# A change to a kernel

A Trainium2 kernel in raw Bass. Each change is traced through the code before it is run; then its result is given, and at the end why.

## The inputs

From the reference program:

~~~python
kernel_name = 'mk_vit_tower_cls_d1_tok_img1024_r4_e984e3'
~~~

The reference program's inputs, by name, type and shape:

~~~text
x: float32 [32, 3, 96, 96]
cls_tok: float32 [1, 1, 256]
L0_tok_W: float32 [256, 768]
L0_tok_b: float32 [256]
L0_tok_class_token: float32 [1, 1, 256]
L0_tok_pos_embedding: float32 [1, 37, 256]
L0_attn_wq_lat: float32 [256, 64]
L0_attn_wk_lat: float32 [256, 64]
L0_attn_wv_lat: float32 [256, 64]
L0_attn_wq_heads: float32 [64, 256]
L0_attn_wk_heads: float32 [64, 256]
L0_attn_wv_heads: float32 [64, 256]
L0_attn_w_proj: float32 [256, 256]
L0_attn_b_proj: float32 [256]
L0_ffn_Win: float32 [256, 64]
L0_ffn_bin_: float32 [64]
L0_ffn_W1: float32 [64, 16]
L0_ffn_b1: float32 [64, 16]
L0_ffn_W2: float32 [64, 16]
L0_ffn_b2: float32 [64]
L0_ffn_Wout: float32 [64, 256]
L0_ffn_bout: float32 [256]
~~~

## The kernel

This version passes the check below. Parts that the changes do not touch are left out, as marked.

~~~python
from contextlib import ExitStack
import concourse.bass as bass
from concourse import mybir
F32 = mybir.dt.float32
BF16 = mybir.dt.bfloat16
ALU = mybir.AluOpType
ACT = mybir.ActivationFunctionType
AX_X = mybir.AxisListType.X
IMAGES = 32
PATCH = 16
GRID = 6
NP = GRID * GRID
T = NP + 2
D = 256
DC = D // 128
KIN = 3 * PATCH * PATCH
KC = KIN // 128
LAT = 64
HEADS = 16
HD = D // HEADS
STRIPS = HEADS // 2
ROWS = 4
M = 64
INNER = 16
KH = INNER // 2
QB = 4
NQ = IMAGES // QB
QT = QB * T
WARM = 11
HALF = QT // 2
S3 = 3
CH = [(0, 3), (3, 3), (6, 2)]
VW = HD + 1
EPS = 1e-5
SCALE = float(HD) ** -0.5
SMALL = {"ident": 128, "causal": T, "parity": 2, "side": 2, "block": STRIPS, "tok_bias": DC, "cls2": 2 * DC,
         "pos0": DC, "pos": DC * NP, "bproj": DC, "bout": DC, "fbin": 1, "fw1": KH, "fb1": KH, "fw2": KH, "fb2": 1}
ATT_W = {"wlat": DC * 3 * LAT, "wqk_heads": D, "wv_heads": D}
FFN_W = {"wproj": DC * D, "win": DC * 2 * M, "wout": D}
def columns(fields, name):
    names = list(fields)
    start = sum(fields[n] for n in names[:names.index(name)])
    return slice(start, start + fields[name])
def build(nc, xT, wT, small_in, att_w_in, ffn_w_in, out):
    with ExitStack() as ctx:
        def sb(name, shape, dt=F32):
            return ctx.enter_context(nc.sbuf_tensor(name, shape, dt))
        def ps(name, shape):
            return ctx.enter_context(nc.psum_tensor(name, shape, F32))
        def sem(name):
            return ctx.enter_context(nc.semaphore(name))
# ... lines 52 to 58 left out
        side = small[:, columns(SMALL, "side")]
# ... lines 60 to 67 left out
        fw1, fb1 = small[:, columns(SMALL, "fw1")], small[:, columns(SMALL, "fb1")]
        fw2, fb2 = small[:, columns(SMALL, "fw2")], small[:, columns(SMALL, "fb2")]
# ... lines 70 to 94 left out
        Kz = sb("Kz", [128, DC, QB, 2, T])
# ... lines 96 to 98 left out
        P = sb("P", [HALF, QB, STRIPS, T])
        PT = sb("PT", [S3 * T, QB, len(CH), 2 * T])
        rsum = sb("rsum", [64 + T, 2, STRIPS * 2])
        y = sb("y", [64 + T, 2, D])
        yT = sb("yT", [128, DC, QB, T])
        h2T = sb("h2T", [128, DC, QT])
        h2_bias = sb("h2_bias", [128, NQ, DC, QT])
        st2 = sb("st2", [HALF, 2, 6])
        mv2 = sb("mv2", [HALF, 2, 2])
        ve2 = sb("ve2", [HALF, 2])
        rstd2 = sb("rstd2", [HALF, 2])
        xn2 = sb("xn2", [HALF, 2, D])
        xn2T = sb("xn2T", [128, DC, QT])
        s = sb("s", [128, QT])
        hid = sb("hid", [128, KH, QT])
        hidw = sb("hidw", [128, KH + 1, QT])
        g = sb("g", [128, QT])
        o = sb("o", [128, DC, QT])
        bank = ps("bank", [128, 8, 512])
        def halves_in(n, width=QT):
            return bank[:, n, 0:DC * width].rearrange("p (c n) -> p c n", c=DC)
        def tiles_in(n):
            return bank[0:HALF, n, :].rearrange("p (t d) -> p t d", t=2)
        def PT_in(n):
            return bank[0:S3 * T, n, 0:2 * len(CH) * 2 * T].rearrange("p (b j n) -> p b j n", b=2, j=len(CH))
        def v_in(n):
            return bank[0:S3 * T, n, :].rearrange("p (b d) -> p b d", b=2)
        def s_in(n):
            return bank[:, n, 0:QT]
        hT1_ps, hT2_ps, h1_ps = halves_in(5, QB * NP), halves_in(0, QB * NP), tiles_in(1)
        scores = bank[0:HALF, 0:ROWS, 0:QB * 2 * T].rearrange("p r (n k) -> p r n k", k=T)
# ... lines 130 to 136 left out
        v_ps = [v_in(6), v_in(7)]
        yT_ps = [bank[:, u, 0:DC * 2 * T].rearrange("p (c t n) -> p c t n", c=DC, t=2) for u in range(2)]
        xnT_ps = halves_in(3)
        q_ps, k_ps = halves_in(4), halves_in(5)
# ... lines 141 to 149 left out
        psum_clear, set_dve, set_pool = sem("psum_clear"), sem("set_dve"), sem("set_pool")
# ... lines 151 to 156 left out
        V_done, V_copied, V_kept = sem("V_done"), sem("V_copied"), sem("V_kept")
        Q_done, Q_kept = sem("Q_done"), sem("Q_kept")
        K_done, K_kept = sem("K_done"), sem("K_kept")
        S_done, max_done, sub_done, exp_done = sem("S_done"), sem("max_done"), sem("sub_done"), sem("exp_done")
        PT_done, PT_kept = sem("PT_done"), sem("PT_kept")
        y_done, rsum_done, y_made = sem("y_done"), sem("rsum_done"), sem("y_made")
        yT_done, yT_kept = sem("yT_done"), sem("yT_kept")
        proj_done, h2T_made, h2_done = sem("proj_done"), sem("h2T_made"), sem("h2_done")
        h_bias_made, h2_bias_made = sem("h_bias_made"), sem("h2_bias_made")
        st2_done, mv2_done, ve2_done, rstd2_done, xn2_made = (
            sem("st2_done"), sem("mv2_done"), sem("ve2_done"), sem("rstd2_done"), sem("xn2_made"))
        xn2T_done, xn2T_kept = sem("xn2T_done"), sem("xn2T_kept")
        s_done, s_kept = sem("s_done"), sem("s_kept")
        hid_made = sem("hid_made")
        affine_made = sem("affine_made")
        hidw_made, g_made = sem("hidw_made"), sem("g_made")
        o_done, o_made, o_out = sem("o_done"), sem("o_made"), sem("o_out")
        x_v = xT.rearrange("q p n -> q p n")
        SET_H = 1 + DC + 2
        SET_DVE = SET_H + 3
        blk = ctx.enter_context(nc.Block())
        def again(n):
            return not isinstance(n, int) or n >= 1
        def steps(eng, step):
            step(0, lambda n: 0 <= n < NQ)
            step(1, lambda n: 0 <= n < NQ)
            with eng.Fori(2, NQ - 2) as q:
                step(q, lambda n: True)
        LAST4, LAST3, LAST2, LAST = NQ - 4, NQ - 3, NQ - 2, NQ - 1
        @blk.sync
        def _(sp):
            sp.dma_start(x_sb[:].rearrange("p k n -> p (k n)"), x_v[0]).then_inc(x_in, 16)
            sp.dma_start(small[:], small_in).then_inc(small_in_sem, 16)
            sp.dma_start(x1_sb[:].rearrange("p k n -> p (k n)"), x_v[1]).then_inc(x1_in, 16)
            sp.dma_start(ffn_w[:], ffn_w_in).then_inc(ffn_w_sem, 16)
            sp.sem_inc(o_out, 16)
            def load(q):
                if isinstance(q, int) and q == 2:
                    sp.wait_ge(hT_done, 2)
                else:
                    sp.wait_ge(hT_done, 2 * q)
                sp.dma_start(x_sb[:].rearrange("p k n -> p (k n)"),
                             x_v[bass.ds(q, 1)].rearrange("a p n -> (a p) n")).then_inc(x_in, 16)
            def store(q):
                sp.wait_ge(o_made, q + 1)
                sp.dma_start(out[bass.ds(q, 1)].rearrange("a p n -> (a p) n"),
                             o[:].rearrange("p c n -> p (c n)")).then_inc(o_out, 16)
            def step(q, have):
                if not isinstance(q, int) or q > 0:
                    load(q + 2)
                if have(q - 2):
                    store(q - 2)
            load(2)
            steps(sp, step)
            for q in (LAST4, LAST3, LAST2, LAST):
                store(q)
            sp.wait_ge(o_out, 16 * (NQ + 1))
        @blk.gpsimd
        def _(pool):
            pool.memset(minus_half[:], -0.5).then_inc(set_pool, 1)
            pool.memset(Vbd[:], 0.0).then_inc(set_pool, 1)
            pool.wait_ge(set_pool, 2)
            pool.wait_ge(small_in_sem, 16)
            for b in range(QB):
                pool.tensor_copy(Vbd[:, b, :, :, HD], block.unsqueeze(2).to_broadcast([S3 * T, STRIPS, 2]))\
                    .then_inc(set_pool, 1)
            def rstd(ve, r, ready, done, n):
                pool.wait_ge(ready, n + 1)
                pool.tensor_tensor(r[:], ve[:], minus_half[:], ALU.pow).then_inc(done, 1)
            def weigh_hidden(q, part):
                rows = slice(part * KH // 2, (part + 1) * KH // 2)
                pool.wait_ge(hid_made, 2 * q + part + 1)
                if again(q) and part == 0:
                    pool.wait_ge(g_made, q)
                pool.tensor_tensor(hidw[:, rows, :], hid[:, rows, :],
                                   fw2[:, rows].unsqueeze(2).to_broadcast([128, KH // 2, QT]), ALU.mult).then_inc(hidw_made, 1)
            def spread_v(q, first_quad=False):
                if not first_quad:
                    pool.wait_ge(y_done, 2 * q)
                for i in range(2):
                    pool.wait_ge(V_copied, 2 * q + i + 1)
                    for b in (2 * i, 2 * i + 1):
                        last = pool.tensor_tensor(
                            Vbd[:, b, :, :, 0:HD], Vc[:, b, :].rearrange("p (s a d) -> p s a d", s=STRIPS, a=2),
                            block.unsqueeze(2).unsqueeze(3).to_broadcast([S3 * T, STRIPS, 2, HD]), ALU.mult)
                last.then_inc(V_kept, 1)
            def add_bproj(q):
                pool.wait_ge(hT_kept, 2 * q + 2)
                pool.tensor_tensor(h_bias[:, bass.ds(q, 1), :, :].rearrange("p a c n -> p (a c) n"),
                                   hT[:].rearrange("p c b t -> p c (b t)"),
                                   bproj.unsqueeze(2).to_broadcast([128, DC, QT]), ALU.add).then_inc(h_bias_made, 1)
            def add_bout(q):
                pool.wait_ge(h2T_made, q + 1)
                pool.tensor_tensor(h2_bias[:, bass.ds(q, 1), :, :].rearrange("p a c n -> p (a c) n"), h2T[:],
                                   boutb.unsqueeze(2).to_broadcast([128, DC, QT]), ALU.add).then_inc(h2_bias_made, 1)
            def rstd1_of(q):
                rstd(ve1, rstd1, ve1_done, rstd1_done, q)
# ... lines 254 to 257 left out
            def step(q, have):
                if have(q + 2):
                    rstd1_of(q + 2)
                    add_bproj(q + 2)
                if have(q - 1):
                    weigh_hidden(q - 1, 0)
                if have(q + 1):
                    spread_v(q + 1)
                rstd(ve2, rstd2, ve2_done, rstd2_done, q)
                add_bout(q)
                if have(q - 1):
                    weigh_hidden(q - 1, 1)
            steps(pool, step)
            weigh_hidden(LAST3, 0)
            spread_v(LAST)
            weigh_hidden(LAST3, 1)
            rstd(ve2, rstd2, ve2_done, rstd2_done, LAST2)
            add_bout(LAST2)
            rstd(ve2, rstd2, ve2_done, rstd2_done, LAST)
            add_bout(LAST)
            weigh_hidden(LAST2, 0)
            weigh_hidden(LAST2, 1)
            weigh_hidden(LAST, 0)
        @blk.scalar
        def _(act):
            for c in range(DC):
                act.dma_start(w_tok[:, c], wT[c]).then_inc(w_tok_in[c], 16)
            act.dma_start(att_w[:], att_w_in).then_inc(att_w_sem, 16)
            act.wait_ge(set_pool, 1)
            act.activation(warm[:], minus_half[0:1, 0:1], ACT.Exp).then_inc(warm_done, 1)
            act.wait_ge(small_in_sem, 16)
            def keep_xnT(q):
                act.wait_ge(xnT_done, q + 1)
                act.activation(xnT[:], xnT_ps, ACT.Copy).then_inc(xnT_kept, 1)
            def keep_lat(q):
                act.wait_ge(lat_done, q + 1)
                if again(q):
                    act.wait_ge(K_done, q)
                    act.wait_ge(V_done, 2 * q)
                act.activation(lat_qk[:], lqk_ps, ACT.Copy).then_inc(lat_kept, 1)
                act.activation(lat_v[:], lv_ps.unsqueeze(2).to_broadcast([LAT, QB, S3, T]), ACT.Copy).then_inc(lat_kept, 1)
            def copy_v(q, i, src):
                if again(q) and i == 0:
                    act.wait_ge(V_kept, q)
                act.wait_ge(V_done, 2 * q + i + 1)
                act.activation(Vc[:, 2 * i:2 * i + 2, :], src, ACT.Copy).then_inc(V_copied, 1)
            def keep_q(q):
                act.wait_ge(Q_done, q + 1)
                if again(q):
                    act.wait_ge(S_done, ROWS * q)
                for a in range(2):
                    act.activation(Qm[:, :, :, a, :].rearrange("p c b t -> p (c b) t"),
                                   q_ps.rearrange("p c (b t) -> p (c b) t", t=T), ACT.Copy,
                                   scale=parity[:, a:a + 1]).then_inc(Q_kept, 1)
            def keep_k(q, src=k_ps):
                act.wait_ge(K_done, q + 1)
                for a in range(2):
                    act.activation(Kz[:, :, :, a, :].rearrange("p c b t -> p (c b) t"),
                                   src.rearrange("p c (b t) -> p (c b) t", t=T), ACT.Copy,
                                   scale=side[:, a:a + 1]).then_inc(K_kept, 1)
            def exponentials(q, r):
                act.wait_ge(sub_done, ROWS * q + r + 1)
                Pr = P[:, :, 2 * r:2 * r + 2, :]
                act.activation(Pr, Pr, ACT.Exp, scale=SCALE).then_inc(exp_done, 1)
            def keep_PT(q, src=PT_ps):
                if again(q):
                    act.wait_ge(y_done, 2 * q)
                for i in range(2):
                    act.wait_ge(PT_done, 2 * q + i + 1)
                    act.activation(PT[:, 2 * i:2 * i + 2, :, :], src[i], ACT.Copy).then_inc(PT_kept, 1)
            def keep_yT(q):
                act.wait_ge(yT_done, q + 1)
                for u in range(2):
                    act.activation(yT[:].rearrange("p c (t u) n -> p c t u n", u=2)[:, :, :, u, :],
                                   yT_ps[u], ACT.Copy).then_inc(yT_kept, 1)
            def keep_xn2T(q, src=xn2T_ps):
                act.wait_ge(xn2T_done, q + 1)
                act.activation(xn2T[:], src, ACT.Copy).then_inc(xn2T_kept, 1)
            def keep_s(q, src=s_ps):
                act.wait_ge(s_done, q + 1)
                if again(q):
                    act.wait_ge(hid_made, 2 * q)
                act.activation(s[:], src, ACT.Identity, bias=fbin[:, 0:1]).then_inc(s_kept, 1)
            def hidden(q, part):
                if part == 0:
                    act.wait_ge(s_kept, q + 1)
                    if again(q):
                        act.wait_ge(hidw_made, 2 * q)
                for k in range(part * KH // 2, (part + 1) * KH // 2):
                    last = act.activation(hid[:, k, :], s[:], ACT.Relu, bias=fb1[:, k:k + 1], scale=fw1[:, k:k + 1])
                last.then_inc(hid_made, 1)
            keep_xnT(0)
            keep_lat(0)
            keep_q(0)
            keep_xnT(1)
            for i in range(2):
                copy_v(0, i, v_ps[i])
            keep_lat(1)
            def step(q, have):
                for r in range(ROWS):
                    exponentials(q, r)
                keep_PT(q)
                if have(q - 1):
                    keep_xn2T(q - 1)
                    keep_s(q - 1)
                    hidden(q - 1, 0)
                if have(q + 1):
                    for i in range(2):
                        copy_v(q + 1, i, v_ps[i])
                keep_yT(q)
                if have(q + 2):
                    keep_xnT(q + 2)
                if have(q + 1):
                    keep_q(q + 1)
                    keep_k(q + 1)
                if have(q - 1):
                    hidden(q - 1, 1)
                if have(q + 2):
                    keep_lat(q + 2)
            steps(act, step)
            exponentials(LAST2, 0)
            keep_q(LAST)
            exponentials(LAST2, 1)
            keep_k(LAST, src=halves_in(7))
            exponentials(LAST2, 2)
            exponentials(LAST2, 3)
            copy_v(LAST, 0, v_in(6))
            keep_PT(LAST2, src=[PT_in(4), PT_in(7)])
            keep_xn2T(LAST3)
            for r in range(ROWS):
                exponentials(LAST, r)
            keep_s(LAST3, src=s_in(7))
            copy_v(LAST, 1, v_in(6))
            hidden(LAST3, 0)
            keep_yT(LAST2)
            keep_PT(LAST, src=[PT_in(3), PT_in(7)])
            hidden(LAST3, 1)
            keep_yT(LAST)
            keep_xn2T(LAST2, src=halves_in(3))
            keep_s(LAST2, src=s_in(7))
            hidden(LAST2, 0)
            keep_xn2T(LAST, src=halves_in(0))
            hidden(LAST2, 1)
            keep_s(LAST, src=s_in(2))
            hidden(LAST, 0)
        @blk.vector
        def _(dve):
            dve.memset(warm_in[:], 0.0).then_inc(warm_set, 1)
            dve.memset(bank[:, 0:2, :], 0.0).then_inc(psum_clear, 1)
            dve.memset(bank[:, 3:5, DC * QT:], 0.0).then_inc(psum_clear, 1)
            dve.memset(rsum[:], 1.0).then_inc(set_dve, 1)
            dve.wait_ge(small_in_sem, 16)
            for c in range(DC):
                dve.tensor_scalar(posb[:, c, :], pos[:, c, :], tok_bias[:, c:c + 1], None, ALU.add).then_inc(set_dve, 1)
            dve.tensor_copy(hT[:, :, :, 0], cls2[:, :, 0].unsqueeze(2).to_broadcast([128, DC, QB])).then_inc(set_dve, 1)
            dve.tensor_tensor(hT[:, :, :, 1], cls2[:, :, 1].unsqueeze(2).to_broadcast([128, DC, QB]),
                              pos0.unsqueeze(2).to_broadcast([128, DC, QB]), ALU.add).then_inc(set_dve, 1)
            dve.wait_ge(set_dve, SET_H)
            def keep_hT(q, src=hT_ps):
                dve.wait_ge(hT_done, 2 * q + 2)
                if again(q):
                    dve.wait_ge(h_done, q)
                    dve.wait_ge(h_bias_made, q)
                for c in range(DC):
                    dve.tensor_tensor(hT[:, c, :, 2:T], src[:, c, :].rearrange("p (b n) -> p b n", b=QB),
                                      posb[:, c, :].unsqueeze(1).to_broadcast([128, QB, NP]), ALU.add).then_inc(hT_kept, 1)
            def stats(src, st, mv, ve, st_done, mv_done, ve_done, n, ready):
                dve.wait_ge(ready, n + 1)
                for t in range(2):
                    dve.bn_stats(st[:, t, :], src[:, t, :]).then_inc(st_done, 1)
                dve.wait_ge(st_done, 2 * n + 2)
                dve.nop(nofuse=True)
                for t in range(2):
                    dve.bn_aggr(mv[:, t, :], st[:, t, :]).then_inc(mv_done, 1)
                dve.wait_ge(mv_done, 2 * n + 2)
                dve.tensor_scalar(ve[:], mv[:, :, 1], EPS, None, ALU.add).then_inc(ve_done, 1)
            def normalize(src, mv, r, dst, r_done, made, n, free):
                dve.wait_ge(r_done, n + 1)
                if again(n):
                    dve.wait_ge(free, n)
                for t in range(2):
                    dve.tensor_scalar(dst[:, t, :], src[:, t, :], mv[:, t, 0:1], r[:, t:t + 1],
                                      ALU.subtract, ALU.mult).then_inc(made, 1)
            def stats1(q, src=h_ps):
                stats(src, st1, mv1, ve1, st1_done, mv1_done, ve1_done, q, h_done)
            def normalize1(q, src=h_ps):
                normalize(src, mv1, rstd1, xn, rstd1_done, xn_made, q, xnT_done)
            def stats2(q, src=h2_ps):
                stats(src, st2, mv2, ve2, st2_done, mv2_done, ve2_done, q, h2_done)
            def normalize2(q, src=h2_ps):
                normalize(src, mv2, rstd2, xn2, rstd2_done, xn2_made, q, xn2T_done)
            def softmax(q):
                if again(q):
                    dve.wait_ge(PT_done, 2 * q)
                def row_max(r):
                    dve.wait_ge(S_done, ROWS * q + r + 1)
                    dve.tensor_reduce(smax[:, r, :], scores[:, r, :, :], AX_X, ALU.max).then_inc(max_done, 1)
                def subtract(r):
                    dve.wait_ge(max_done, ROWS * q + r + 1)
                    dve.tensor_tensor(P[:, :, 2 * r:2 * r + 2, :],
                                      scores[:, r, :, :].rearrange("p (b a) k -> p b a k", b=QB),
                                      smax[:, r, :].rearrange("p (b a) -> p b a", b=QB).unsqueeze(3)
                                      .to_broadcast([HALF, QB, 2, T]), ALU.subtract).then_inc(sub_done, 1)
                row_max(0)
                for r in range(1, ROWS):
                    row_max(r)
                    subtract(r - 1)
                subtract(ROWS - 1)
            def weighted_values(q):
                for t in range(2):
                    dve.wait_ge(y_done, 2 * q + t + 1)
                    for u in range(2):
                        rows = slice(64 * u, 64 * u + T)
                        last = dve.reciprocal(rsum[rows, t, :].rearrange("p (s a) -> p s a", a=2), y_ps[t][rows, :, :, HD])
                    last.then_inc(rsum_done, 1)
                if again(q):
                    dve.wait_ge(yT_done, q)
                for t in range(2):
                    dve.wait_ge(rsum_done, 2 * q + t + 1)
                    dve.tensor_tensor(y[:, t, :].rearrange("p (s a d) -> p s a d", s=STRIPS, a=2),
                                      y_ps[t][:, :, :, 0:HD],
                                      rsum[:, t, :].rearrange("p (s a) -> p s a", a=2).unsqueeze(3)
                                      .to_broadcast([64 + T, STRIPS, 2, HD]), ALU.mult).then_inc(y_made, 1)
            def residual2(q):
                dve.wait_ge(proj_done, q + 1)
                dve.wait_ge(h_bias_made, q + 1)
                if again(q):
                    dve.wait_ge(h2_done, q)
                    dve.wait_ge(h2_bias_made, q)
                dve.tensor_tensor(h2T[:], proj_ps, h_bias[:, bass.ds(q, 1), :, :].rearrange("p a c n -> p (a c) n"),
                                  ALU.add).then_inc(h2T_made, 1)
            def sum_hidden(q):
                dve.wait_ge(hidw_made, 2 * q + 2)
                if again(q):
                    dve.wait_ge(o_done, q)
                dve.tensor_reduce(g[:], hidw[:].rearrange("p k n -> p n k"), AX_X, ALU.add).then_inc(g_made, 1)
            def result(q, src=o_ps):
                dve.wait_ge(o_done, q + 1)
                dve.wait_ge(h2_bias_made, q + 1)
                dve.wait_ge(o_out, 16 * (q + 1))
                dve.tensor_tensor(o[:], src, h2_bias[:, bass.ds(q, 1), :, :].rearrange("p a c n -> p (a c) n"),
                                  ALU.add).then_inc(o_made, 1)
            keep_hT(0)
            dve.tensor_copy(ident_bf[:], ident[0:HALF, 0:HALF]).then_inc(set_dve, 1)
            dve.tensor_copy(causal_bf[:], causal.unsqueeze(1).to_broadcast([HALF, QB * 2, T])).then_inc(set_dve, 1)
            dve.tensor_copy(hidw[:, KH, :], fb2.to_broadcast([128, QT])).then_inc(set_dve, 1)
            stats1(0)
            keep_hT(1, hT1_ps)
            normalize1(0)
            stats1(1, h1_ps)
            normalize1(1, h1_ps)
            keep_hT(2, hT2_ps)
            dve.wait_ge(K_done, 1)
            for a in range(2):
                dve.tensor_scalar(Kz[:, :, :, a, :].rearrange("p c b t -> p (c b) t"),
                                  k_ps.rearrange("p c (b t) -> p (c b) t", t=T), side[:, a:a + 1], None,
                                  ALU.mult).then_inc(K_kept, 1)
            def step(q, have):
                softmax(q)
                if have(q - 1):
                    normalize2(q - 1)
                    keep_hT(q + 2)
                if have(q + 2):
                    stats1(q + 2)
                weighted_values(q)
                if have(q + 2):
                    normalize1(q + 2)
                if have(q - 2):
                    sum_hidden(q - 2)
                    result(q - 2)
                residual2(q)
                stats2(q)
            def hidden_and_weigh(q):
                dve.wait_ge(s_kept, q + 1)
                dve.wait_ge(hidw_made, 2 * q)
                for k in range(KH // 2, KH):
                    dve.tensor_scalar(hid[:, k, :], s[:], fw1[:, k:k + 1], fb1[:, k:k + 1],
                                      ALU.mult, ALU.add).then_inc(affine_made, 1)
                dve.wait_ge(affine_made, KH // 2)
                rows = slice(KH // 2, KH)
                dve.scalar_tensor_tensor(hidw[:, rows, :], hid[:, rows, :], 0.0,
                                         fw2[:, rows].unsqueeze(2).to_broadcast([128, KH // 2, QT]),
                                         ALU.max, ALU.mult).then_inc(hidw_made, 1)
            steps(dve, step)
            softmax(LAST2)
            normalize2(LAST3)
            sum_hidden(LAST4)
            softmax(LAST)
            weighted_values(LAST2)
            result(LAST4)
            residual2(LAST2)
            weighted_values(LAST)
            stats2(LAST2, src=tiles_in(2))
            residual2(LAST)
            normalize2(LAST2, src=tiles_in(2))
            stats2(LAST)
            sum_hidden(LAST3)
            normalize2(LAST)
            result(LAST3, src=halves_in(4))
            sum_hidden(LAST2)
            hidden_and_weigh(LAST)
            result(LAST2, src=halves_in(1))
            sum_hidden(LAST)
            result(LAST, src=halves_in(6))
        @blk.tensor
        def _(pe):
            mm = pe.matmul
            pe.wait_ge(warm_set, 1)
            for _ in range(WARM):
                mm(bank[:, 7, :], warm_in[:, 0:128], warm_in[:], start=True, stop=True)
            def patches(q, c, src=x_sb, dst=hT_ps, ks=range(KC)):
                for k in ks:
                    last = mm(dst[:, c, :], w_tok[:, c, k, :], src[:, k, :], start=(k == 0), stop=(k == KC - 1))
                if KC - 1 in ks:
                    last.then_inc(hT_done, 1)
            def token_major(q, dst=h_ps):
                pe.wait_ge(hT_kept, 2 * q + 2)
                for t in range(2):
                    for c in range(DC):
                        last = pe.transpose(dst[:, t, c * 128:(c + 1) * 128],
                                            hT[:, c, 2 * t:2 * t + 2, :].rearrange("p b t -> p (b t)"), ident[:])
                last.then_inc(h_done, 1)
            def xn_transposes(q):
                for t in range(2):
                    pe.wait_ge(xn_made, 2 * q + t + 1)
                    for c in range(DC):
                        last = pe.transpose(xnT_ps[:, c, t * HALF:(t + 1) * HALF], xn[:, t, c * 128:(c + 1) * 128],
                                            ident[0:HALF, 0:HALF])
                last.then_inc(xnT_done, 1)
            def latents(q):
                pe.wait_ge(xnT_kept, q + 1)
                for c in range(DC):
                    mm(lqk_ps, wlat[:, c, 0:2 * LAT], xnT[:, c, :], start=(c == 0), stop=(c == DC - 1))
                for c in range(DC):
                    last = mm(lv_ps.rearrange("p b t -> p (b t)"), wlat[:, c, 2 * LAT:3 * LAT], xnT[:, c, :],
                              start=(c == 0), stop=(c == DC - 1))
                last.then_inc(lat_done, 1)
            def values(q, i, dst):
                pe.wait_ge(lat_kept, 2 * q + 2)
                for b in range(2):
                    last = mm(dst[:, b, :], lat_v[:, 2 * i + b, :, :].rearrange("p s t -> p (s t)"), wvh[:],
                              start=True, stop=True)
                last.then_inc(V_done, 1)
            def queries_keys(q, k_dst=k_ps):
                pe.wait_ge(lat_kept, 2 * q + 2)
                for c in range(DC):
                    last = mm(q_ps[:, c, :], wqk_heads[0:LAT, c * 128:(c + 1) * 128],
                              lat_qk[0:LAT, :], start=True, stop=True)
                last.then_inc(Q_done, 1)
                for c in range(DC):
                    last = mm(k_dst[:, c, :], wqk_heads[LAT:128, c * 128:(c + 1) * 128],
                              lat_qk[LAT:128, :], start=True, stop=True)
                last.then_inc(K_done, 1)
            def all_scores(q):
                pe.wait_ge(Q_kept, 2 * q + 2)
                pe.wait_ge(K_kept, 2 * q + 2)
                for r in range(ROWS):
                    mm(scores[:, r, :, :].rearrange("p n k -> p (n k)"), ident_bf[:],
                       causal_bf[:].rearrange("p n k -> p (n k)"), start=True, stop=False, skip_group_check=True)
                for c in range(DC):
                    for b in range(QB):
                        for half in range(2):
                            r = 2 * c + half
                            rows = slice(64 * half, 64 * half + 64)
                            last = mm(scores[:, r, 2 * b:2 * b + 2, :].rearrange("p a k -> p (a k)"),
                                      Qm[rows, c, b, :, :].rearrange("p a t -> p (a t)"),
                                      Kz[rows, c, b, :, :].rearrange("p a t -> p (a t)"),
                                      start=False, stop=(b == QB - 1), skip_group_check=True)
                            if b == QB - 1:
                                last.then_inc(S_done, 1)
            def p_transposes(q, dst=PT_ps):
                pe.wait_ge(exp_done, ROWS * (q + 1))
                for i in range(2):
                    for b in range(2):
                        for j, (s0, n) in enumerate(CH):
                            last = pe.transpose(dst[i][0:n * T, b, j, :],
                                                P[:, 2 * i + b, s0:s0 + n, :].rearrange("p s k -> p (s k)"),
                                                ident[0:HALF, 0:HALF])
                    last.then_inc(PT_done, 1)
            def attend(q, t):
                if t == 0:
                    pe.wait_ge(V_kept, q + 1)
                pe.wait_ge(PT_kept, 2 * q + t + 1)
                for j, (s0, n) in enumerate(CH):
                    for a in range(2):
                        for u in range(2):
                            b = 2 * t + u
                            last = mm(y_ps[t][64 * u:64 * u + T, s0:s0 + n, a, :],
                                      PT[0:n * T, b, j, a * T:(a + 1) * T], Vbd[0:n * T, b, s0:s0 + n, a, :],
                                      start=True, stop=True)
                last.then_inc(y_done, 1)
            def y_transposes(q):
                pe.wait_ge(y_made, 2 * q + 2)
                pe.nop(nofuse=True)
                for t in range(2):
                    for c in range(DC):
                        for u in range(2):
                            last = pe.transpose(yT_ps[u][:, c, t, :], y[64 * u:64 * u + T, t, c * 128:(c + 1) * 128],
                                                ident[64 * u:64 * u + T, 64 * u:64 * u + T])
                last.then_inc(yT_done, 1)
            def project(q):
                pe.wait_ge(yT_kept, 2 * q + 2)
                for c in range(DC):
                    for k in range(DC):
                        last = mm(proj_ps[:, c, :], wproj[:, k, c * 128:(c + 1) * 128],
                                  yT[:, k, :, :].rearrange("p b t -> p (b t)"), start=(k == 0), stop=(k == DC - 1))
                last.then_inc(proj_done, 1)
            def h2_transposes(q, dst=h2_ps):
                pe.wait_ge(h2T_made, q + 1)
                for t in range(2):
                    for c in range(DC):
                        last = pe.transpose(dst[:, t, c * 128:(c + 1) * 128], h2T[:, c, t * HALF:(t + 1) * HALF], ident[:])
                last.then_inc(h2_done, 1)
            def xn2_transposes(q, dst=xn2T_ps):
                pe.wait_ge(xn2_made, 2 * q + 2)
                for t in range(2):
                    for c in range(DC):
                        last = pe.transpose(dst[:, c, t * HALF:(t + 1) * HALF], xn2[:, t, c * 128:(c + 1) * 128],
                                            ident[0:HALF, 0:HALF])
                last.then_inc(xn2T_done, 1)
            def ffn_in_product(q, dst=s_ps):
                pe.wait_ge(xn2T_kept, q + 1)
                for c in range(DC):
                    last = mm(dst, win[:, c, :], xn2T[:, c, :], start=(c == 0), stop=(c == DC - 1))
                last.then_inc(s_done, 1)
            def ffn_out_product(q, dst=o_ps):
                pe.wait_ge(g_made, q + 1)
                for c in range(DC):
                    last = mm(dst[:, c, :], wout[:, c * 128:(c + 1) * 128], g[:], start=True, stop=True)
                last.then_inc(o_done, 1)
            first_half, second_half = range(KC // 2), range(KC // 2, KC)
            pe.wait_ge(psum_clear, 2)
# ... lines 690 to 703 left out
            latents(0)
            patches(2, 1, dst=hT2_ps)
            queries_keys(0)
            xn_transposes(1)
            values(0, 0, v_ps[0])
            pe.wait_ge(set_dve, SET_DVE)
            pe.wait_ge(hT_kept, 6)
            pe.wait_ge(xnT_kept, 2)
            all_scores(0)
            values(0, 1, v_ps[1])
            pe.wait_ge(V_copied, 2)
            latents(1)
            pe.wait_ge(ffn_w_sem, 16)
            def step(q, have):
                if not isinstance(q, int) or q > 0:
                    pe.wait_ge(x_in, 16 * (q + 2))
                    for c in range(DC):
                        patches(q + 2, c)
                p_transposes(q)
                if have(q - 1):
                    xn2_transposes(q - 1)
                token_major(q + 2)
                attend(q, 0)
                if have(q - 1):
                    pe.wait_ge(xn2T_kept, q)
                attend(q, 1)
                if have(q - 1):
                    ffn_in_product(q - 1)
                for i in range(2):
                    values(q + 1, i, v_ps[i])
                y_transposes(q)
                if have(q - 1):
                    pe.wait_ge(s_kept, q)
                xn_transposes(q + 2)
                queries_keys(q + 1)
                if have(q - 2):
                    ffn_out_product(q - 2)
                pe.wait_ge(V_copied, 2 * q + 4)
                project(q)
                latents(q + 2)
                pe.wait_ge(K_kept, 2 * q + 4)
                h2_transposes(q)
                if have(q - 2):
                    pe.wait_ge(o_made, q - 1)
                all_scores(q + 1)
            steps(pe, step)
            queries_keys(LAST, k_dst=halves_in(7))
            values(LAST, 0, v_in(6))
            pe.wait_ge(Q_kept, 2 * NQ)
            pe.wait_ge(K_kept, 2 * NQ)
            p_transposes(LAST2, dst=[PT_in(4), PT_in(7)])
            xn2_transposes(LAST3)
            all_scores(LAST)
            pe.wait_ge(PT_kept, 2 * LAST)
            ffn_in_product(LAST3, dst=s_in(7))
            attend(LAST2, 0)
            attend(LAST2, 1)
            pe.wait_ge(V_copied, 2 * LAST + 1)
            values(LAST, 1, v_in(6))
            pe.wait_ge(exp_done, ROWS * NQ)
            y_transposes(LAST2)
            ffn_out_product(LAST4)
            pe.wait_ge(s_kept, LAST3 + 1)
            p_transposes(LAST, dst=[PT_in(3), PT_in(7)])
            pe.wait_ge(V_copied, 2 * NQ)
            project(LAST2)
            attend(LAST, 0)
            attend(LAST, 1)
            pe.wait_ge(o_made, LAST4 + 1)
            h2_transposes(LAST2, dst=tiles_in(2))
            y_transposes(LAST)
            project(LAST)
            xn2_transposes(LAST2, dst=halves_in(3))
            h2_transposes(LAST)
            ffn_in_product(LAST2, dst=s_in(7))
            ffn_out_product(LAST3, dst=halves_in(4))
            xn2_transposes(LAST, dst=halves_in(0))
            ffn_in_product(LAST, dst=s_in(2))
            ffn_out_product(LAST2, dst=halves_in(1))
            ffn_out_product(LAST, dst=halves_in(6))
def kernel(**inputs):
    import numpy as np
    import concourse.bacc as bacc
    from concourse.bass_utils import run_bass_kernel_spmd as run
    a = {k: np.ascontiguousarray(v) for k, v in inputs.items()}
    def halves(v):
        return v.reshape(DC, 128, -1).transpose(1, 0, 2)
# ... lines 791 to 793 left out
    def pack(fields, parts):
        box = np.zeros((128, sum(fields.values())), np.float32)
        for name in fields:
            v = parts[name].reshape(parts[name].shape[0], -1)
            box[:v.shape[0], columns(fields, name)] = v
        return box
    def inner(v):
        return v.reshape(M, 2, KH).transpose(1, 0, 2).reshape(128, KH)
    key, row, part = np.arange(T), np.arange(HALF) % T, np.arange(128)[:, None]
# ... lines 803 to 839 left out
    for name, v in arrays.items():
        v = np.ascontiguousarray(v)
        feed["in_" + name] = v
        aps.append(nc.dram_tensor("in_" + name, v.shape, F32, kind="ExternalInput").ap())
    out = nc.dram_tensor("out", (NQ, 128, DC * QT), F32, kind="ExternalOutput").ap()
# ... lines 845 to 849 left out
~~~

## The check

Each version is built for the chip and then run in the instruction-level simulator with its race detector on. The run must end, and the outputs must be finite and agree with the reference within bounds. A version can fail by a data race, a semaphore race, a deadlock, NaN or inf, wrong values, a read of memory that it has not written, or a refusal by the build. The simulator fills memory that was never written with NaN and refuses most reads of bytes that still belong to an earlier tile. The race detector takes semaphore waits and drains, with what follows from them, as order. Queue order serves between TensorE's matmuls and transposes, except in the row-tile case below; on another engine it does not order a compute instruction's write after an earlier compute instruction's read, whatever the distance. It also counts as data races, when nothing orders them, two engines on one PSUM bank and 32-partition quadrant, reads included; two matmuls from different row tiles of one tiling mode into one bank and quadrant; and two Pool instructions in which different Q7 cores both read or both write the same 16 partitions, the cores being counted from each operand's start partition. A wait on an engine's compute instruction covers its earlier compute instructions. Most reads of SBUF or PSUM bytes last written under another tensor's name are refused, padding included.

## Change 1, to the kernel above

~~~diff
--- before.py
+++ after.py
@@ -26,6 +26,7 @@
 QB = 4
 NQ = IMAGES // QB
 QT = QB * T
+HALVINGS = 3
 WARM = 11
 HALF = QT // 2
 S3 = 3
@@ -112,6 +113,8 @@
         s = sb("s", [128, QT])
         hid = sb("hid", [128, KH, QT])
         hidw = sb("hidw", [128, KH + 1, QT])
+        hid_last = sb("hid_last", [128, KH, QT])
+        hidw_last = sb("hidw_last", [128, KH + 1, QT])
         g = sb("g", [128, QT])
         o = sb("o", [128, DC, QT])
         bank = ps("bank", [128, 8, 512])
@@ -169,11 +172,13 @@
         s_done, s_kept = sem("s_done"), sem("s_kept")
         hid_made = sem("hid_made")
         affine_made = sem("affine_made")
+        halved = sem("halved")
+        hidw_dve_made = sem("hidw_dve_made")
         hidw_made, g_made = sem("hidw_made"), sem("g_made")
         o_done, o_made, o_out = sem("o_done"), sem("o_made"), sem("o_out")
         x_v = xT.rearrange("q p n -> q p n")
         SET_H = 1 + DC + 2
-        SET_DVE = SET_H + 3
+        SET_DVE = SET_H + 4
         blk = ctx.enter_context(nc.Block())
         def again(n):
             return not isinstance(n, int) or n >= 1
@@ -223,12 +228,12 @@
             def rstd(ve, r, ready, done, n):
                 pool.wait_ge(ready, n + 1)
                 pool.tensor_tensor(r[:], ve[:], minus_half[:], ALU.pow).then_inc(done, 1)
-            def weigh_hidden(q, part):
+            def weigh_hidden(q, part, src=hid, dst=hidw):
                 rows = slice(part * KH // 2, (part + 1) * KH // 2)
                 pool.wait_ge(hid_made, 2 * q + part + 1)
-                if again(q) and part == 0:
+                if again(q) and part == 0 and dst is hidw:
                     pool.wait_ge(g_made, q)
-                pool.tensor_tensor(hidw[:, rows, :], hid[:, rows, :],
+                pool.tensor_tensor(dst[:, rows, :], src[:, rows, :],
                                    fw2[:, rows].unsqueeze(2).to_broadcast([128, KH // 2, QT]), ALU.mult).then_inc(hidw_made, 1)
             def spread_v(q, first_quad=False):
                 if not first_quad:
@@ -267,17 +272,29 @@
                 add_bout(q)
                 if have(q - 1):
                     weigh_hidden(q - 1, 1)
+            def sum_hidden(q):
+                pool.wait_ge(hidw_made, 2 * q + 2)
+                pool.wait_ge(o_done, q)
+                for i in range(HALVINGS):
+                    rows = KH >> (i + 1)
+                    if i > 0:
+                        pool.wait_ge(halved, i)
+                    pool.tensor_tensor(hidw[:, 0:rows, :], hidw[:, 0:rows, :], hidw[:, rows:2 * rows, :],
+                                       ALU.add).then_inc(halved, 1)
+                pool.wait_ge(halved, HALVINGS)
+                pool.tensor_tensor(g[:], hidw[:, 0, :], hidw[:, KH, :], ALU.add).then_inc(g_made, 1)
             steps(pool, step)
+            spread_v(LAST)
             weigh_hidden(LAST3, 0)
-            spread_v(LAST)
             weigh_hidden(LAST3, 1)
+            sum_hidden(LAST3)
             rstd(ve2, rstd2, ve2_done, rstd2_done, LAST2)
             add_bout(LAST2)
             rstd(ve2, rstd2, ve2_done, rstd2_done, LAST)
             add_bout(LAST)
             weigh_hidden(LAST2, 0)
             weigh_hidden(LAST2, 1)
-            weigh_hidden(LAST, 0)
+            weigh_hidden(LAST, 0, src=hid_last, dst=hidw_last)
         @blk.scalar
         def _(act):
             for c in range(DC):
@@ -309,11 +326,11 @@
                     act.activation(Qm[:, :, :, a, :].rearrange("p c b t -> p (c b) t"),
                                    q_ps.rearrange("p c (b t) -> p (c b) t", t=T), ACT.Copy,
                                    scale=parity[:, a:a + 1]).then_inc(Q_kept, 1)
-            def keep_k(q, src=k_ps):
+            def keep_k(q):
                 act.wait_ge(K_done, q + 1)
                 for a in range(2):
                     act.activation(Kz[:, :, :, a, :].rearrange("p c b t -> p (c b) t"),
-                                   src.rearrange("p c (b t) -> p (c b) t", t=T), ACT.Copy,
+                                   k_ps.rearrange("p c (b t) -> p (c b) t", t=T), ACT.Copy,
                                    scale=side[:, a:a + 1]).then_inc(K_kept, 1)
             def exponentials(q, r):
                 act.wait_ge(sub_done, ROWS * q + r + 1)
@@ -338,24 +355,28 @@
                 if again(q):
                     act.wait_ge(hid_made, 2 * q)
                 act.activation(s[:], src, ACT.Identity, bias=fbin[:, 0:1]).then_inc(s_kept, 1)
-            def hidden(q, part):
+            def hidden(q, part, dst=hid):
                 if part == 0:
                     act.wait_ge(s_kept, q + 1)
-                    if again(q):
+                    if again(q) and dst is hid:
                         act.wait_ge(hidw_made, 2 * q)
                 for k in range(part * KH // 2, (part + 1) * KH // 2):
-                    last = act.activation(hid[:, k, :], s[:], ACT.Relu, bias=fb1[:, k:k + 1], scale=fw1[:, k:k + 1])
+                    last = act.activation(dst[:, k, :], s[:], ACT.Relu, bias=fb1[:, k:k + 1], scale=fw1[:, k:k + 1])
                 last.then_inc(hid_made, 1)
             keep_xnT(0)
             keep_lat(0)
             keep_q(0)
             keep_xnT(1)
-            for i in range(2):
-                copy_v(0, i, v_ps[i])
+            copy_v(0, 0, v_ps[0])
+            exponentials(0, 0)
+            copy_v(0, 1, v_in(5))
+            for r in range(1, ROWS):
+                exponentials(0, r)
             keep_lat(1)
             def step(q, have):
-                for r in range(ROWS):
-                    exponentials(q, r)
+                if not isinstance(q, int) or q > 0:
+                    for r in range(ROWS):
+                        exponentials(q, r)
                 keep_PT(q)
                 if have(q - 1):
                     keep_xn2T(q - 1)
@@ -378,19 +399,18 @@
             exponentials(LAST2, 0)
             keep_q(LAST)
             exponentials(LAST2, 1)
-            keep_k(LAST, src=halves_in(7))
             exponentials(LAST2, 2)
             exponentials(LAST2, 3)
             copy_v(LAST, 0, v_in(6))
+            copy_v(LAST, 1, v_in(1))
             keep_PT(LAST2, src=[PT_in(4), PT_in(7)])
             keep_xn2T(LAST3)
             for r in range(ROWS):
                 exponentials(LAST, r)
             keep_s(LAST3, src=s_in(7))
-            copy_v(LAST, 1, v_in(6))
+            keep_PT(LAST, src=[PT_in(3), PT_in(6)])
+            keep_yT(LAST2)
             hidden(LAST3, 0)
-            keep_yT(LAST2)
-            keep_PT(LAST, src=[PT_in(3), PT_in(7)])
             hidden(LAST3, 1)
             keep_yT(LAST)
             keep_xn2T(LAST2, src=halves_in(3))
@@ -399,7 +419,7 @@
             keep_xn2T(LAST, src=halves_in(0))
             hidden(LAST2, 1)
             keep_s(LAST, src=s_in(2))
-            hidden(LAST, 0)
+            hidden(LAST, 0, dst=hid_last)
         @blk.vector
         def _(dve):
             dve.memset(warm_in[:], 0.0).then_inc(warm_set, 1)
@@ -486,32 +506,39 @@
                     dve.wait_ge(h2_bias_made, q)
                 dve.tensor_tensor(h2T[:], proj_ps, h_bias[:, bass.ds(q, 1), :, :].rearrange("p a c n -> p (a c) n"),
                                   ALU.add).then_inc(h2T_made, 1)
-            def sum_hidden(q):
-                dve.wait_ge(hidw_made, 2 * q + 2)
+            def sum_hidden(q, src=hidw):
+                if src is hidw_last:
+                    dve.wait_ge(hidw_made, 2 * q + 1)
+                    dve.wait_ge(hidw_dve_made, 1)
+                else:
+                    dve.wait_ge(hidw_made, 2 * q + 2)
                 if again(q):
                     dve.wait_ge(o_done, q)
-                dve.tensor_reduce(g[:], hidw[:].rearrange("p k n -> p n k"), AX_X, ALU.add).then_inc(g_made, 1)
+                dve.tensor_reduce(g[:], src[:].rearrange("p k n -> p n k"), AX_X, ALU.add).then_inc(g_made, 1)
             def result(q, src=o_ps):
                 dve.wait_ge(o_done, q + 1)
                 dve.wait_ge(h2_bias_made, q + 1)
                 dve.wait_ge(o_out, 16 * (q + 1))
                 dve.tensor_tensor(o[:], src, h2_bias[:, bass.ds(q, 1), :, :].rearrange("p a c n -> p (a c) n"),
                                   ALU.add).then_inc(o_made, 1)
+            def keep_k(q, src):
+                dve.wait_ge(K_done, q + 1)
+                for a in range(2):
+                    dve.tensor_scalar(Kz[:, :, :, a, :].rearrange("p c b t -> p (c b) t"),
+                                      src.rearrange("p c (b t) -> p (c b) t", t=T), side[:, a:a + 1], None,
+                                      ALU.mult).then_inc(K_kept, 1)
             keep_hT(0)
             dve.tensor_copy(ident_bf[:], ident[0:HALF, 0:HALF]).then_inc(set_dve, 1)
             dve.tensor_copy(causal_bf[:], causal.unsqueeze(1).to_broadcast([HALF, QB * 2, T])).then_inc(set_dve, 1)
-            dve.tensor_copy(hidw[:, KH, :], fb2.to_broadcast([128, QT])).then_inc(set_dve, 1)
+            for values in (hidw, hidw_last):
+                dve.tensor_copy(values[:, KH, :], fb2.to_broadcast([128, QT])).then_inc(set_dve, 1)
             stats1(0)
             keep_hT(1, hT1_ps)
             normalize1(0)
             stats1(1, h1_ps)
             normalize1(1, h1_ps)
             keep_hT(2, hT2_ps)
-            dve.wait_ge(K_done, 1)
-            for a in range(2):
-                dve.tensor_scalar(Kz[:, :, :, a, :].rearrange("p c b t -> p (c b) t"),
-                                  k_ps.rearrange("p c (b t) -> p (c b) t", t=T), side[:, a:a + 1], None,
-                                  ALU.mult).then_inc(K_kept, 1)
+            keep_k(0, k_ps)
             def step(q, have):
                 softmax(q)
                 if have(q - 1):
@@ -529,35 +556,34 @@
                 stats2(q)
             def hidden_and_weigh(q):
                 dve.wait_ge(s_kept, q + 1)
-                dve.wait_ge(hidw_made, 2 * q)
                 for k in range(KH // 2, KH):
-                    dve.tensor_scalar(hid[:, k, :], s[:], fw1[:, k:k + 1], fb1[:, k:k + 1],
+                    dve.tensor_scalar(hid_last[:, k, :], s[:], fw1[:, k:k + 1], fb1[:, k:k + 1],
                                       ALU.mult, ALU.add).then_inc(affine_made, 1)
                 dve.wait_ge(affine_made, KH // 2)
                 rows = slice(KH // 2, KH)
-                dve.scalar_tensor_tensor(hidw[:, rows, :], hid[:, rows, :], 0.0,
+                dve.scalar_tensor_tensor(hidw_last[:, rows, :], hid_last[:, rows, :], 0.0,
                                          fw2[:, rows].unsqueeze(2).to_broadcast([128, KH // 2, QT]),
-                                         ALU.max, ALU.mult).then_inc(hidw_made, 1)
+                                         ALU.max, ALU.mult).then_inc(hidw_dve_made, 1)
             steps(dve, step)
             softmax(LAST2)
+            keep_k(LAST, halves_in(7))
             normalize2(LAST3)
             sum_hidden(LAST4)
             softmax(LAST)
             weighted_values(LAST2)
             result(LAST4)
+            weighted_values(LAST)
             residual2(LAST2)
-            weighted_values(LAST)
             stats2(LAST2, src=tiles_in(2))
             residual2(LAST)
             normalize2(LAST2, src=tiles_in(2))
             stats2(LAST)
-            sum_hidden(LAST3)
+            result(LAST3, src=halves_in(4))
             normalize2(LAST)
-            result(LAST3, src=halves_in(4))
+            hidden_and_weigh(LAST)
             sum_hidden(LAST2)
-            hidden_and_weigh(LAST)
+            sum_hidden(LAST, src=hidw_last)
             result(LAST2, src=halves_in(1))
-            sum_hidden(LAST)
             result(LAST, src=halves_in(6))
         @blk.tensor
         def _(pe):
@@ -710,9 +736,10 @@
             pe.wait_ge(hT_kept, 6)
             pe.wait_ge(xnT_kept, 2)
             all_scores(0)
-            values(0, 1, v_ps[1])
-            pe.wait_ge(V_copied, 2)
+            values(0, 1, v_in(5))
             latents(1)
+            pe.wait_ge(sub_done, 3)
+            token_major(2)
             pe.wait_ge(ffn_w_sem, 16)
             def step(q, have):
                 if not isinstance(q, int) or q > 0:
@@ -722,7 +749,8 @@
                 p_transposes(q)
                 if have(q - 1):
                     xn2_transposes(q - 1)
-                token_major(q + 2)
+                if not isinstance(q, int) or q > 0:
+                    token_major(q + 2)
                 attend(q, 0)
                 if have(q - 1):
                     pe.wait_ge(xn2T_kept, q)
@@ -749,34 +777,33 @@
             steps(pe, step)
             queries_keys(LAST, k_dst=halves_in(7))
             values(LAST, 0, v_in(6))
+            pe.wait_ge(sub_done, ROWS * LAST2 + 2)
+            values(LAST, 1, v_in(1))
             pe.wait_ge(Q_kept, 2 * NQ)
             pe.wait_ge(K_kept, 2 * NQ)
             p_transposes(LAST2, dst=[PT_in(4), PT_in(7)])
             xn2_transposes(LAST3)
+            pe.wait_ge(V_copied, 2 * NQ)
             all_scores(LAST)
-            pe.wait_ge(PT_kept, 2 * LAST)
+            attend(LAST2, 0)
+            pe.wait_ge(xn2T_kept, LAST3 + 1)
+            attend(LAST2, 1)
             ffn_in_product(LAST3, dst=s_in(7))
-            attend(LAST2, 0)
-            attend(LAST2, 1)
-            pe.wait_ge(V_copied, 2 * LAST + 1)
-            values(LAST, 1, v_in(6))
-            pe.wait_ge(exp_done, ROWS * NQ)
+            pe.wait_ge(sub_done, ROWS * LAST + 3)
+            ffn_out_product(LAST4)
+            p_transposes(LAST, dst=[PT_in(3), PT_in(6)])
             y_transposes(LAST2)
-            ffn_out_product(LAST4)
-            pe.wait_ge(s_kept, LAST3 + 1)
-            p_transposes(LAST, dst=[PT_in(3), PT_in(7)])
-            pe.wait_ge(V_copied, 2 * NQ)
-            project(LAST2)
             attend(LAST, 0)
             attend(LAST, 1)
+            project(LAST2)
+            y_transposes(LAST)
             pe.wait_ge(o_made, LAST4 + 1)
             h2_transposes(LAST2, dst=tiles_in(2))
-            y_transposes(LAST)
             project(LAST)
+            h2_transposes(LAST)
+            ffn_out_product(LAST3, dst=halves_in(4))
             xn2_transposes(LAST2, dst=halves_in(3))
-            h2_transposes(LAST)
             ffn_in_product(LAST2, dst=s_in(7))
-            ffn_out_product(LAST3, dst=halves_in(4))
             xn2_transposes(LAST, dst=halves_in(0))
             ffn_in_product(LAST, dst=s_in(2))
             ffn_out_product(LAST2, dst=halves_in(1))
~~~

### Trace

1. Hunks in order.
 - `HALVINGS = 3`; new SBUF `hid_last` [128,8,152], `hidw_last` [128,9,152]; semaphores `halved`, `hidw_dve_made`; `SET_DVE` becomes SET_H + 4.
 - Pool: `weigh_hidden` gains src/dst; `sum_hidden` on Pool for LAST3; `spread_v(LAST)` moves first.
 - Activation: `keep_k(LAST)` goes to Vector; `hidden` gains dst; the prologue reads v from bank 5 and runs the quad 0 exponentials; the tail moves `copy_v(LAST, 1)` to bank 1 and PT of LAST to banks 3 and 6.
 - Vector: `sum_hidden` src, `keep_k`, the last hidden into its own buffers, tail reordered.
 - TensorE: prologue `values(0, 1, v_in(5))`, `token_major(2)` early; tail reordered.

2. Space. New bytes per partition: 8·152·4 = 4864 and 9·152·4 = 5472, about 10 KiB. h2_bias is 8·2·152·4 = 9728 and h_bias presumably the same; Vbd 4·8·2·17·4 = 4352; weights wT 2·6·128·4 = 6144. The whole is far under 208 KiB as far as printed; some tensors are left out.

3. `SET_DVE`: after SET_H come ident_bf, causal_bf, and two hidw copies, so 4. It matches. The loop name `values` is in the Vector function only, so TensorE's `values` is untouched. `hidw_last[:, KH]` is written by Vector; the read in `sum_hidden(LAST)` is Vector, far later. Is there a wait? The writer incs set_dve; TensorE waits SET_DVE and Vector waits on its products later, so the order is transitive.

4. Pool `sum_hidden(LAST3)`, q=5: waits hidw_made ≥ 12 and o_done ≥ 5. Loop: i=0 rows=4, reads 0:4 and 4:8, writes 0:4; i=1 waits halved 1, rows=2; i=2 waits halved 2, rows=1. Then halved 3, g = hidw[0] + hidw[8]. In-place same-index operands are legal. hidw row 8 holds fb2, written by Vector, covered by set_dve order through TensorE. Do both operands read the same partitions across cores? Both start at partition 0. The g write against TensorE's read of g for `ffn_out_product(LAST4)`: o_done ≥ 5 means quads 0–4 done. LAST4 = 4, so that closes. g_made write order after Vector's `sum_hidden(4)`: o_done 5 follows g_made 5. The increment to 6 is ordered after it.
 hidw reads by Vector in `sum_hidden(4)` precede Pool's `weigh_hidden(5,0)` through g_made ≥ 5. Next `weigh_hidden(6,0)` waits g_made ≥ 6, which is Pool's own g. Good.
 Semaphore race on g_made between engines: Pool incs the sixth, Vector the seventh in `sum_hidden(6)`, which waits o_done ≥ 6, hence g_made 6. Waits are ordered.

5. hidw_made: now only Pool increments. Count per quad is 2: LAST2 gives 14, LAST part 0 gives 15. Vector `sum_hidden(LAST)`: ≥ 15 plus hidw_dve_made 1. `hidden_and_weigh` dropped `wait_ge(hidw_made, 14)`; it guarded hid and hidw, now separate buffers. hid_last rows 4..7 by Vector, rows 0..3 by Activation, disjoint. affine_made ≥ 4. hid_last part 0: Activation writes, Pool waits hid_made ≥ 15. LAST part 1 is never run, total 15. Correct.
 `keep_s(LAST)` waits hid_made ≥ 14 before overwriting s. Vector's read of s in `hidden_and_weigh(7)` waits s_kept 8. Fine.
 In `hidden(6)`, hid is rewritten after hidw_made ≥ 12. Pool read done. Good.

6. Prologue. TensorE: `values(0,0)` bank 6; `all_scores(0)` banks 0–3; `values(0,1)` into bank 5. Bank 5 held k_ps (halves_in(5)) read by Vector `keep_k(0)`; `all_scores(0)` waits K_kept ≥ 2, so that is closed. hT1_ps in bank 5 was read earlier still. `latents(1)` formerly followed `V_copied ≥ 2`; now that wait is gone. Where do lqk_ps and lv_ps sit? Left out. Since v_ps = banks 6 and 7, and the old wait before `latents(1)` came after values in 7, the latents likely share bank 7 or 6. If bank 6, the read by `copy_v(0,0)` needs order before `latents(1)`. In the step, `V_copied ≥ 2q+4` precedes project and latents, and `values(q+1, 0)` into bank 6 has no wait beyond lat_kept. lat_kept follows latents in those banks, so the latents may occupy 6 or 7. With values(0,0) issued into bank 6 before `all_scores(0)` but values(0,1) only after it, the first wait set (`xnT_kept ≥ 2`, set_dve) orders neither. The split suggests bank 7 was busy then.

7. What order can `latents(1)` claim against `copy_v(0,0)` of bank 6? `latents` waits xnT_kept ≥ 2, and Activation's `keep_xnT(1)` precedes copy_v. No printed wait covers copy_v(0,0). So if lqk_ps or lv_ps is in bank 6 there is a race; the move of values(0,1) to bank 5 frees bank 7 only. `latents(q+2)` in the step follows `V_copied ≥ 2q+4`, consistent with either bank. lqk uses 152 columns and lv 152, which fit together in one bank; two starts in one bank to disjoint columns are sequential groups. The author moved v1 out of bank 7, consistent with latents in bank 7. In the tail, K of LAST goes to bank 7 after the step's `latents(LAST)`, with values(LAST,0) in bank 6. `lat_kept` covers both. The placement is left out and not guessed.

8. `keep_lat(1)` on Activation follows the exponentials. It waits lat_done 2, K_done 1, V_done 2: TensorE posts all before. `exponentials(0,0)` waits sub_done 1, fed by `all_scores(0)`. Then `copy_v(0,1)` needs V_done 2. No cycle: Vector `softmax(0)` needs only S_done. Afterward TensorE waits sub_done ≥ 3, then `token_major(2)` into h_ps. With sub_done 3, scores banks 0, 1, 2 are released; bank 3 needs 4. h2_ps and h_ps are unseen. In the old step, `token_major(q+2)` followed `exp_done ≥ 4(q+1)`. The author uses 3 deliberately, consistent with h_ps at bank 2 or lower. `tiles_in(2)` in the tail is given explicitly for h2.
 hT: `hT_kept ≥ 6` is waited. h_done goes to 3; `keep_hT(3)` waits h_done ≥ 3, unaffected.
 Step 0 then does p_transposes(0), no token_major; step 1 does token_major(3). Vector step 0 `stats1(2)` waits h_done 3, fine. xn_transposes(2) in bank 3 after exp_done 4.
 Later in bank 5: in step 0, `queries_keys(1)`; the banks of PT_ps are unseen. `queries_keys(1)` waits lat_kept ≥ 4; `keep_lat(1)` follows copy_v(0,1) on Activation, so covered. p_transposes(0) waits exp_done ≥ 4, which Activation increments after copy_v(0,1). Covered. patches(3) is in step 1.

9. Tail. values(LAST,1) into bank 1 after sub_done ≥ 26: sub_done counts for q=6 start at 24, so r=0,1 are done and banks 0,1 free. yT reads there are older. Activation copies it, then TensorE waits V_copied ≥ 16 before all_scores(LAST). Activation copy_v(7,0) waits V_kept ≥ 7; spread_v(6) ran in the Pool loop step 5. Vc rewrite is fine. Deadlock? Activation: keep_q(7) needs Q_done, issued; S_done ≥ 28 posted. exps need Vector softmax(6), no dependence. K by Vector after softmax(6): K_done 8. Vector `keep_k` overwrites Kz while all_scores(6) read it: softmax(6) waited S_done 28, closed.
 V_copied 16 comes before keep_PT(6), which needs PT_done; no circle.

10. p_transposes(6) writes banks 4 and 7. K of LAST read in 7 by Vector: K_kept 16, closed. Q in 4: Q_kept 16. xn2_transposes(5) dst xn2T_ps waits xn2_made ≥ 12: Vector normalize2(5) after keep_k. Its bank is unseen; in the step it follows p_transposes, and `xn2T_kept` guards attend(q,1), so it shares y_ps[1]'s bank; the tail keeps that wait before attend(6,1). 
 all_scores(7) writes 0–3; softmax(6) reads: K_kept after softmax(6) on Vector, closed.
 `attend(6,0)` waits V_kept ≥ 7, PT_kept 13. `ffn_in_product(5)` into bank 7 formerly had PT_kept ≥ 14; now attend(6,1) waits PT_kept ≥ 14 first. Closed.

11. `sub_done ≥ 31` then ffn_out_product(4) into o_ps; then p_transposes(7) waits exp_done 32. Bank 6: v_in(6) for LAST read, V_copied 16. Bank 3: scores r=3, exp_done 32. o_ps probably bank 2, since the `o_made` wait precedes tiles_in(2). g_made ≥ 5 by Vector before softmax(7): Vector's sum_hidden(4) waits hidw_made ≥ 10, given. Good.
 P in softmax(7) waits PT_done ≥ 14.
 Bank 3 PT and attend(6) y_ps: y_ps unseen, probably banks 5 and 6? 272 columns per half do not fit twice in a bank, so y_ps takes two. The parent issued values(LAST,1) into 6 right after attend(LAST2) without a y_made wait, so y_ps cannot be bank 6 there. `project(LAST2)`, formerly behind V_copied 16, now follows attend(LAST,1), which waits PT_kept 16: bank 6 PT reads are finished either way.
 PT_in(6) reads 114 partitions, while j=2 writes only 76; v_in(6) earlier wrote 114 partitions × 512 columns, so nothing unwritten is read.

12. Was an implied order lost by moving h2_transposes(LAST) before xn2_transposes(LAST2)? The latter waits xn2_made 14, which used to put normalize2(6)'s mv2 read before stats2(7). Now h2_done 8 does not imply it. But `dve.wait_ge(st_done, 2 * n + 2)` at 16 waits on bn_stats issued after normalize2(6); a wait on an instruction covers its earlier ones, so bn_aggr's mv2 write is ordered. st2's older read is covered by mv_done 14. rstd2: Pool's write waits ve2_done 8, after that.
 weighted_values(7) rewrites rsum after y_done 15, which follows y_transposes(6) and y_made 14. xn2 rewrite waits xn2T_done 7.

13. Bank 7: ffn_in(6) lost s_kept ≥ 6. It waits xn2T_kept 7, incremented after keep_s(5) on Activation. Bank 4: ffn_out(5) follows y_made 16. Bank 6: ffn_out(7) waits g_made 8, after residual2(7). Bank 2: ffn_in(7) follows normalize2(6) by xn2_made.
 Tail progress: ffn_out(5) needs g 6 from Pool, which needs hid 12 and o_done 5; Vector's result(5) follows. hidden_and_weigh(7) needs s_kept 8, from ffn_in(7), issued before ffn_out(6). Then sum_hidden(6), g 7, ffn_out(6), sum_hidden(7). No cycle.

14. Weighing. Every printed hazard closes. The riskiest new access is `latents(1)` without V_copied, whose banks are left out; next `token_major(2)` behind `sub_done` 3. mv2's reuse closes by the st_done wait. The forecast is a pass, with a bank race as the main alternative.

Verdict before the run: it passes the check (chance of passing: 79 in 100).

### Result

The version passed the check.

## Why change 1 passed

A near version failed with a semaphore race:

~~~text
SemaphoreRace: DVE (I-952) waits for semaphore $159 hidw_made >= 14, which can be met by Pool (I-249) (incremented it to 13), Pool (I-251) (incremented it to 14) and also by Pool (I-249) (incremented it to 13), DVE (I-950) (incremented it to 15): on hardware the wait may pass after either.
~~~

From that version to this one:

~~~diff
--- before.py
+++ after.py
@@ -174,4 +174,5 @@
         affine_made = sem("affine_made")
         halved = sem("halved")
+        hidw_dve_made = sem("hidw_dve_made")
         hidw_made, g_made = sem("hidw_made"), sem("g_made")
         o_done, o_made, o_out = sem("o_done"), sem("o_made"), sem("o_out")
@@ -507,5 +508,9 @@
                                   ALU.add).then_inc(h2T_made, 1)
             def sum_hidden(q, src=hidw):
-                dve.wait_ge(hidw_made, 2 * q + 2)
+                if src is hidw_last:
+                    dve.wait_ge(hidw_made, 2 * q + 1)
+                    dve.wait_ge(hidw_dve_made, 1)
+                else:
+                    dve.wait_ge(hidw_made, 2 * q + 2)
                 if again(q):
                     dve.wait_ge(o_done, q)
@@ -559,5 +564,5 @@
                 dve.scalar_tensor_tensor(hidw_last[:, rows, :], hid_last[:, rows, :], 0.0,
                                          fw2[:, rows].unsqueeze(2).to_broadcast([128, KH // 2, QT]),
-                                         ALU.max, ALU.mult).then_inc(hidw_made, 1)
+                                         ALU.max, ALU.mult).then_inc(hidw_dve_made, 1)
             steps(dve, step)
             softmax(LAST2)
~~~

The easiest place to break is the Vector tail, where `hidden_and_weigh(LAST)` now stands before `sum_hidden(LAST2)`. The near version counted its product on `hidw_made`, which Pool also increments. Pool I-249 (likely `weigh_hidden(LAST2, 0)`) gives 13 and I-251 (likely `weigh_hidden(LAST2, 1)`) gives 14. The wait for 14 could also be met by I-249 plus DVE I-950, so rows 4 to 7 of `hidw` could be summed before Pool had written them.

The rule comes from the message: different sets of increments must not be able to meet one wait, so that it may pass after either. Here `.then_inc(hidw_dve_made, 1)` gives Vector its own semaphore. Only Pool then raises `hidw_made`: 14 means both halves of LAST2, and 15 adds the first half of LAST. `sum_hidden(LAST, src=hidw_last)` waits for `hidw_made` at 15 and for `hidw_dve_made` at 1.

The kernel before the change shared `hidw_made` safely. It ran `sum_hidden(LAST2)` first, and `hidden_and_weigh` held `dve.wait_ge(hidw_made, 2 * q)`, which is 14, ahead of its own increment. The change removes both protections, and the separate semaphore replaces them. `g_made` still has two incrementing engines, but `o_done` orders them.

On a chip. No chip run of this version is shown, and a pass in the simulator leaves that open.

The trace in hindsight. The forecast was right. Step 5 decided it: only Pool increments `hidw_made`, giving 14 and 15, with Vector counted on `hidw_dve_made`. It did not say that the reordered tail makes a shared count unsafe, and step 14 named `latents(1)` as the riskiest access instead. Step 4 correctly ordered Pool's sixth `g_made` increment before Vector's seventh.

Steps 6 to 8 and parts of 10 and 11 rested on left-out bank assignments or guesses about them. The pass settles for the checker that `latents(1)` without `V_copied` and `token_major(2)` behind `sub_done` at 3 leave no unordered conflict; it does not reveal the banks.

To carry over. When a tail is reordered so that one engine's increment moves ahead of a wait on a semaphore another engine also raises, list every set of increments that can reach the waited value, and check that each increment the wait does not count is ordered after the wait or after the increments it counts, or that each engine has its own semaphore.
